# A change to a kernel

A Trainium2 kernel in raw Bass. Each change is traced through the code before it is run; then its result is given, and at the end why.

## The inputs

From the reference program:

~~~python
kernel_name = 'mk_xattn_seq_d1_seqx_r2_8eb94e'
_drawn_inputs = setup_inputs
def setup_inputs(seed: int=0):
    np.random.seed(seed)
    _w = jnp.asarray
    def _rec_inputs():
        import jax
        import jax.numpy as jnp
        _rk = jax.random.key(seed)
        x = -0.000125 + 0.9999 * jax.random.normal(jax.random.fold_in(_rk, 1), (16, 256, 1024), jnp.float32)
        _lenS = 256 - jax.random.randint(jax.random.fold_in(_rk, 7), (16,), 0, max(1, 256 // 4) + 1, jnp.int32)
        _lenS2 = 256 - jax.random.randint(jax.random.fold_in(_rk, 8), (16,), 0, max(1, 256 // 4) + 1, jnp.int32)
        _ctx_1024P = jax.random.normal(jax.random.fold_in(_rk, 11), (16, 16, 512), jnp.float32)
        _ctx_1024c = jax.random.dirichlet(jax.random.fold_in(_rk, 511), 0.3 * jnp.ones((16,), jnp.float32), (16, 256))
        _ctx_1024t = jnp.einsum('bsk,bkd->bsd', _ctx_1024c, _ctx_1024P)
        _ctx_1024t = _ctx_1024t * jax.lax.rsqrt(jnp.mean(jnp.square(_ctx_1024t)) + 1e-12) * 0.953939
        ctx_1024 = 4.13588e-05 + 0.999923 * (_ctx_1024t + 0.3 * jax.random.normal(jax.random.fold_in(_rk, 611), (16, 256, 512), jnp.float32))
        return (x, ctx_1024)
    x, ctx_1024 = _rec_inputs()
    def _L0_xattn_setup():
        import jax, jax.numpy as jnp
        import numpy as np
        EPS = 1e-06
        def _rmsnorm(x, w):
            var = jnp.mean(jnp.square(x), axis=-1, keepdims=True)
            return x * jax.lax.rsqrt(var + EPS) * w
        key = jax.random.key(seed)
        ks = jax.random.split(key, 6)
        B, N, M = (4, 2048, 1024)
        d_model, memory_dim = (1024, 512)
        hidden_states = jax.random.normal(ks[0], (B, N, d_model), dtype=jnp.float32)
        memory = jax.random.normal(ks[1], (B, M, memory_dim), dtype=jnp.float32)
        W_mem = jax.random.normal(ks[2], (d_model, memory_dim), dtype=jnp.float32) / np.sqrt(memory_dim)
        W_gate = jax.random.normal(ks[3], (d_model, 2 * d_model), dtype=jnp.float32) / np.sqrt(2 * d_model)
        b_gate = jax.random.normal(ks[4], (d_model,), dtype=jnp.float32) * 0.01
        norm_w = jnp.ones((d_model,), dtype=jnp.float32)
        return {'hidden_states': hidden_states, 'memory': memory, 'W_mem': W_mem, 'W_gate': W_gate, 'b_gate': b_gate, 'norm_w': norm_w}
    _L0_xattn_all = _L0_xattn_setup()
    _L0_xattn_in = {k: v for k, v in _L0_xattn_all.items() if k in ('W_mem', 'W_gate', 'b_gate', 'norm_w')}
    del _L0_xattn_all
    return {'x': x, 'ctx_1024': ctx_1024, 'L0_xattn_W_mem': _L0_xattn_in['W_mem'], 'L0_xattn_W_gate': _L0_xattn_in['W_gate'], 'L0_xattn_b_gate': _L0_xattn_in['b_gate'], 'L0_xattn_norm_w': _L0_xattn_in['norm_w']}
def setup_inputs(seed=0):
    import zlib
    import numpy as np
    out = dict(_drawn_inputs(seed))
    spreads = {'L0_xattn_norm_w': (1.0, 0.2)}
    factors = {'L0_xattn_b_gate': 50.264}
    for name, (base, spread) in spreads.items():
        noise = np.random.default_rng([zlib.crc32(name.encode()), seed]).standard_normal(out[name].shape)
        drawn = base * np.exp(spread * noise) if base else spread * noise
        out[name] = jnp.asarray(drawn.astype(out[name].dtype))
    for name, factor in factors.items():
        out[name] = (out[name] * factor).astype(out[name].dtype)
    return out
~~~

## The kernel

This version passes the check below. Parts that the changes do not touch are left out, as marked.

~~~python
from contextlib import ExitStack
import concourse.bass as bass
from concourse import mybir
F32 = mybir.dt.float32
F32R = mybir.dt.float32r
ACT = mybir.ActivationFunctionType
ALU = mybir.AluOpType
AX = mybir.AxisListType
PART = 128
BLK = 32
QUADS = PART // BLK
BANK = 512
EPS = 1e-6
def build(nc, x, ctx_in, w_mem, w_gate, b_gate, norm_w, out):
    B, N, D = x.shape
    M, E = ctx_in.shape[1:]
    NB, MB = N // PART, M // PART
    KD, KE = D // PART, E // PART
    HALVES = D // BANK
    DQ, EQ = D // QUADS, E // QUADS
    SCALE = 1.0 / float(D) ** 0.5
    DMA = 16
    with ExitStack() as ctx:
        def sem(name):
            return ctx.enter_context(nc.semaphore(name))
        def const(name, shape, dtype):
            return ctx.enter_context(nc.sbuf_tensor(name, shape, dtype))
        wt_h, wt_l = (const(f"wt_{s}", [PART, KE, D], F32R) for s in "hl")
        k_h, k_l = (const(f"k_{s}", [PART, KE, D], F32R) for s in "hl")
        g1_h = const("g1_h", [PART, KD, D], F32R)
# ... lines 31 to 37 stand in the diff
        def at(name, shape, dtype, mem, kb):
            return nc.alloc_sbuf_tensor_at(name, shape, dtype, offset=nc.lookup_mloc(mem).addr + kb * KB)
        norm = at("norm", [PART, D], F32, norm_mem, 0)
        g1_l = at("g1_l", [PART, KD, D], F32R, g1_l_mem, 0)
        wn_h = at("wn_h", [PART, KD, E], F32R, g1_l_mem, 0)
        wn_l = at("wn_l", [PART, KD, E], F32R, g1_l_mem, 16)
# ... lines 44 to 48 left out
        g2_l = at("g2_l", [PART, 2, 4, DQ], F32R, work, 24)
        ct_h = at("ct_h", [PART, KE, M], F32R, work, 32)
        ct_l = at("ct_l", [PART, KE, M], F32R, work, 36)
        pt_h = at("pt_h", [PART, KD, M], F32R, work, 32)
        pt_l = at("pt_l", [PART, KD, M], F32R, work, 40)
        pt32 = at("pt32", [PART, KD, M], F32, work, 40)
# ... lines 55 to 60 stand in the diff
        gate = at("gate", [PART, D], F32, work, 56)
        stage = at("stage", [PART, D], F32, work, 60)
        turned = at("turned", [PART, D], F32, work, 64)
        ring = [stage] + [at(f"ring{i}", [PART, D], F32, work, 48 + 4 * (i - 1)) for i in range(1, 4)]
        turned_bufs = [turned, at("turned_b", [PART, D], F32, norm_mem, 0),
# ... lines 66 to 68 left out
        meansq, guarded, rstd = stat[:, 8:8 + NB], stat[:, 10:10 + NB], stat[:, 12:12 + NB]
        minus_half, eps = stat[:, 14:15], stat[:, 15:16]
        half_sq = stat[:, 16:16 + HALVES]
        psum = ctx.enter_context(nc.psum_tensor("psum", [PART, 8, BANK], F32))
        def bank(i):
# ... lines 74 to 89 stand in the diff
        cn_high, cn_ready = sem("cn_high"), sem("cn_ready")
        p_mm, p_high, p_ready = sem("p_mm"), sem("p_high"), sem("p_ready")
        p_turned = sem("p_turned")
        pt_high, pt_ready = sem("pt_high"), sem("pt_ready")
# ... lines 94 to 108 stand in the diff
        pos = {item: n for n, item in enumerate(items)}
# ... lines 110 to 122 stand in the diff
            return mat[rows0:rows0 + n_rows, col0:col0 + n_cols].rearrange("(i c) f -> c i f", c=BLK)
        def on_stage(stage_buf, q, i_count):
            return stage_buf[BLK * q:BLK * q + BLK, :].rearrange("c (i f) -> c i f", i=i_count)
        def load_item(sp, n):
            kind, i = items[n]
            buf, done = ring[n % 4], ring_in[n % 4]
            for q in range(QUADS):
                if kind == "wn":
                    r0 = DQ * q + BLK * 2 * i
                    sp.dma_start(buf[BLK * q:BLK * q + BLK, :].rearrange("r (k e) -> r k e", k=2),
                                 w_mem[r0:r0 + 2 * BLK, :].rearrange("(k r) e -> r k e", k=2)).then_inc(done, DMA)
                elif kind in ("g1", "g2"):
                    g, h = g_piece(kind, i)
                    col = (D if kind == "g2" else 0) + DQ * q + PART * h
                    sp.dma_start(on_stage(buf, q, 8), blocks(w_gate, 256 * g, 256, col, PART)).then_inc(done, DMA)
                elif kind == "wt":
                    sp.dma_start(on_stage(buf, q, 8), blocks(w_mem, 256 * i, 256, EQ * q, EQ)).then_inc(done, DMA)
                elif kind == "ct":
                    sp.dma_start(on_stage(buf, q, 8), blocks(ctx_in[0], 0, M, EQ * q, EQ)).then_inc(done, DMA)
                else:
                    sp.dma_start(on_stage(buf, q, 4),
                                 blocks(x[0], PART * i, PART, DQ * q, DQ)).then_inc(done, DMA)
        def g_piece(kind, i):
            return (i // 2, i % 2) if kind == "g2" else (i % 4, i // 4)
        def turn_views(src, dst, i_count):
# ... lines 148 to 153 stand in the diff
            if kind == "wn":
                return (ring[n % 4][:, :].rearrange("p (k e) -> p k e", k=2),
                        wn_h[:, 2 * i:2 * i + 2, :], wn_l[:, 2 * i:2 * i + 2, :])
            if kind == "xt":
                v = src[:, :].rearrange("p (k n) -> p k n", k=KD)
# ... lines 159 to 167 left out
                return v, ct_h[:, :, :], ct_l[:, :, :]
            g, h = g_piece(kind, i)
            return (v, g1_h[:, 4 * h:4 * h + 4, 256 * g:256 * g + 256],
                    g1_l[:, 4 * h:4 * h + 4, 256 * g:256 * g + 256])
        def p_tile(t):
# ... lines 173 to 178 stand in the diff
        BLOCKS_BEFORE = NB * B - 1
        block = ctx.enter_context(nc.Block())
        @block.sync
# ... lines 182 to 241 stand in the diff
                             ).then_inc(out_done[NB - 1], DMA)
            for nb in range(NB):
# ... lines 244 to 255 stand in the diff
                    pool.wait_ge(item_h, n + 1)
                    if item[0] == "g1":
# ... lines 258 to 263 stand in the diff
                    pool.tensor_tensor(guarded[:, nb:nb + 1], meansq[:, nb:nb + 1], eps,
                                       ALU.add).then_inc(guarded_done, 1)
                    pool.wait_ge(guarded_done, done)
                    pool.tensor_tensor(rstd[:, nb:nb + 1], guarded[:, nb:nb + 1], minus_half,
                                       ALU.pow).then_inc(rstd_ready, 1)
# ... lines 269 to 273 left out
            pool.tensor_tensor(half_sq[:, 0:1], half_sq[:, 0:1], eps, ALU.add).then_inc(guarded_done, 1)
            pool.wait_ge(guarded_done, BLOCKS_BEFORE + 1)
            pool.wait_ge(sq_done, BLOCKS_BEFORE + 2)
            pool.tensor_tensor(guarded[:, 1:2], half_sq[:, 0:1], half_sq[:, 1:2], ALU.add).then_inc(guarded_done, 1)
            pool.wait_ge(guarded_done, BLOCKS_BEFORE + 2)
            pool.tensor_tensor(rstd[:, 1:2], guarded[:, 1:2], minus_half, ALU.pow).then_inc(rstd_ready, 1)
        @block.scalar
        def _(act):
            def copy(dst, src):
                return nc.scalar.activation(dst, src, ACT.Copy)
            def item(n):
                kind, i = items[n]
# ... lines 286 to 296 stand in the diff
                     psum[:, 4 * (g % 2):4 * (g % 2) + 4, 0:DQ]).then_inc(k_high, 1)
            for n in range(n_before_k):
                item(n)
                if items[n] in K_PARTS:
                    k_part(K_PARTS[items[n]])
            for i in range(4):
                item(pos["g1", i])
            k_part(3)
            def square(b, nb):
                act.wait_ge(f_ready, 2 * b + nb + 1)
                nc.scalar.activation(turned[:, :], xrow[nb][:, :], ACT.Square, scale=SCALE,
# ... lines 308 to 324 stand in the diff
                                         scale=SCALE, accum_out=rowsum[:, nb:nb + 1]).then_inc(exp_done, 1)
                act.wait_ge(s_mm, b + 1)
# ... lines 327 to 334 stand in the diff
                         bank(6 + i)).then_inc(tt_high, 1)
                if not last:
                    act.wait_ge(xt_used, b + 1)
                    for nb in range(NB):
                        act.wait_ge(xs_moved, 2 * b + nb + 1)
                        copy(xt_h[:, :, PART * nb:PART * nb + PART],
                             turned[:, :].rearrange("p (k n) -> p k n", k=KD)).then_inc(xt_high, 1)
                    act.wait_ge(cs_moved, b + 1)
                    act.wait_ge(m_mm, b + 1)
                    copy(ct_h[:, :, :], turned[:, :].rearrange("p (k n) -> p k n", k=KE)).then_inc(ct_high, 1)
                for nb in range(NB - 1 if last else NB):
                    done = 2 * b + nb + 1
                    act.wait_ge(z_ready, done)
                    nc.scalar.activation(gate[:, :], gate[:, :], ACT.Tanh, scale=0.5).then_inc(tanh_done, 1)
                    if nb == 0:
                        square(b, 0)
# ... lines 351 to 358 left out
            def square_half(half):
                act.wait_ge(f_ready, BLOCKS_BEFORE + half + 1)
# ... lines 361 to 368 left out
        def _(dve):
            def low(dst, src, high):
                return nc.vector.tensor_tensor(dst, src, high.bitcast(F32), ALU.subtract)
            def turn(n):
                kind, i = items[n]
                dve.wait_ge(ring_in[n % 4], ring_count(n))
                before = [m for m in range(n) if items[m][0] != "wn" and turned_buf(m) == turned_buf(n)]
# ... lines 376 to 389 stand in the diff
                low(k_l[:, :, cols], psum[:, 4 * (g % 2):4 * (g % 2) + 4, 0:DQ], k_h[:, :, cols]).then_inc(k_ready, 1)
            turn(0)
            for n in range(n_before_k):
                if n + 1 < n_before_k and items[n + 1][0] != "wn":
                    turn(n + 1)
                if items[n] not in POOL_ITEMS:
                    cut(n)
                if items[n] in K_PARTS:
                    k_part(K_PARTS[items[n]])
            for i in range(4):
                turn(pos["g1", i])
# ... lines 401 to 408 stand in the diff
                                               ALU.mult, ALU.mult).then_inc(row_ready, 1)
            def turn_p(b, mb):
                tile = psum[:, 4 * mb:4 * mb + 2, :].rearrange("p j (k q c) -> p (j k) q c", q=QUADS, c=BLK)
                for qm in range(QUADS):
                    col = PART * mb + BLK * qm
                    for q in range(QUADS):
# ... lines 415 to 444 stand in the diff
                nc.vector.tensor_scalar(negmax, rowmax, -SCALE, None, ALU.mult).then_inc(negmax_done, 1)
                dve.wait_ge(exp_done, 2 * b + 2)
                nc.vector.reciprocal(rowinv, rowsum).then_inc(inv_done, 1)
                dve.wait_ge(inv_done, b + 1)
# ... lines 449 to 464 stand in the diff
                        for n in (-2, -1):
                            dve.wait_ge(*is_cut(len(items) + n))
                    else:
                        dve.wait_ge(ct_ready, b)
                    turn_x(0)
                for i in range(2):
                    dve.wait_ge(tt_high, 2 * b + i + 1)
                    rows = slice(2 * i, 2 * i + 2)
                    low(ctt_l[:, rows, :].rearrange("p j n -> p (j n)"), bank(6 + i),
                        ctt_h[:, rows, :].rearrange("p j n -> p (j n)")).then_inc(tt_ready, 1)
                if not last:
                    for nb in range(NB):
                        if nb == 1:
                            dve.wait_ge(xt_ready, 2 * b + 1)
                            turn_x(1)
                        dve.wait_ge(xt_high, 2 * b + nb + 1)
                        cols = slice(PART * nb, PART * nb + PART)
                        low(xt_l[:, :, cols], turned[:, :].rearrange("p (k n) -> p k n", k=KD),
# ... lines 483 to 489 stand in the diff
                        ct_h[:, :, :]).then_inc(ct_ready, 1)
                if first:
                    dve.wait_ge(consts_in, 2 * DMA)
                for nb in range(NB - 1 if last else NB):
                    done = 2 * b + nb + 1
                    dve.wait_ge(gate_mm, done)
                    if nb == 1:
                        dve.wait_ge(f_ready, done - 1)
                    nc.vector.tensor_tensor(gate[:, :], psum[:, 2 * nb:2 * nb + 2, :].rearrange("p h c -> p (h c)"),
                                            bias[:, :], ALU.add).then_inc(z_ready, 1)
                    if nb == 1:
                        scale_rows(b, 0)
                    dve.wait_ge(tanh_done, done)
# ... lines 503 to 512 stand in the diff
            batch(B - 1, False, True)
            nb = NB - 1
            def add_bias(half):
                dve.wait_ge(gate_mm, BLOCKS_BEFORE + half + 1)
                nc.vector.tensor_tensor(stage[:, HALF[half]], bank(2 * nb + half), bias[:, HALF[half]],
                                        ALU.add).then_inc(z_ready, 1)
            def gated_sum(half):
                count = BLOCKS_BEFORE + half + 1
                dve.wait_ge(tanh_done, count)
                nc.vector.scalar_tensor_tensor(stage[:, HALF[half]], stage[:, HALF[half]], 1.0,
                                               bank(4 + 2 * nb + half), ALU.add, ALU.mult).then_inc(gm_ready, 1)
                dve.wait_ge(gm_ready, count)
                dve.wait_ge(xrow_in[nb], DMA * B)
                nc.vector.scalar_tensor_tensor(xrow[nb][:, HALF[half]], stage[:, HALF[half]], 0.5,
                                               xrow[nb][:, HALF[half]], ALU.mult, ALU.add).then_inc(f_ready, 1)
            dve.wait_ge(cn_ready, B)
# ... lines 529 to 533 left out
            dve.wait_ge(rstd_ready, NB * B)
            for half in range(HALVES):
                nc.vector.scalar_tensor_tensor(xrow[nb][:, HALF[half]], xrow[nb][:, HALF[half]], rstd[:, nb:nb + 1],
                                               norm[:, HALF[half]], ALU.mult, ALU.mult).then_inc(row_ready, 1)
        @block.tensor
        def _(pe):
            def product(tiles, pairs, start=True, stop=True):
                last = [None] * len(tiles)
                for i, ((ah, al), moving) in enumerate(pairs):
# ... lines 543 to 545 left out
                    for t, (tile, (mh, ml)) in enumerate(zip(tiles, moving)):
                        last[t] = nc.tensor.matmul(tile, al, mh, start=False, stop=stop and i == len(pairs) - 1)
                return last
            for g in range(4):
                if g >= 2:
# ... lines 551 to 559 stand in the diff
                            cols = slice(PART * e, PART * e + PART)
                            last = product([psum[:, 4 * (g % 2) + e, 0:DQ]],
                                           [((wn_h[:, kd, cols], wn_l[:, kd, cols]),
                                             [(g2_h[:, h, n, :], g2_l[:, h, n, :])])],
                                           start=kd == 0, stop=kd == KD - 1)
                    last[0].then_inc(g2_used, 1)
            def batch(b, first, last_batch):
                if first:
                    pe.wait_ge(*is_cut(pos["ct", 0]))
                else:
                    pe.wait_ge(ct_ready, b)
                for mb in range(MB):
                    if first:
                        pe.wait_ge(k_ready, 3 + mb)
                    elif mb == 0:
                        pe.wait_ge(z_ready, 2 * b - 1)
                    else:
                        pe.wait_ge(gm_ready, 2 * b - 1)
                    rows = slice(PART * mb, PART * mb + PART)
                    tiles = [bank(p_tile(2 * mb + j)[2]) for j in range(2)]
                    for last in product(tiles, [((ct_h[:, k, rows], ct_l[:, k, rows]),
                                                 [(wt_h[:, k, cols], wt_l[:, k, cols]) for cols in HALF])
                                                for k in range(KE)]):
                        last.then_inc(p_mm, 1)
                def gate_x(nb, k0, k1):
                    rows = slice(PART * nb, PART * nb + PART)
                    return product([bank(2 * nb), bank(2 * nb + 1)],
                                   [((xt_h[:, k, rows], xt_l[:, k, rows]),
                                     [(g1_h[:, k, cols], g1_l[:, k, cols]) for cols in HALF])
                                    for k in range(k0, k1)], start=k0 == 0, stop=False)[-1]
                if first:
                    for i in range(4):
                        pe.wait_ge(*is_cut(pos["g1", i]))
                    pe.wait_ge(*is_cut(pos["xt", 1]))
                else:
                    pe.wait_ge(xt_ready, 2 * b)
                    pe.wait_ge(z_ready, 2 * b)
                gate_x(1, 0, 4)
                if first:
                    for i in range(4, 8):
# ... lines 600 to 629 stand in the diff
                    last = product([bank(6 + j // 2)[:, N * (j % 2):N * (j % 2) + N]],
                                   [((ctt_h[:, j, PART * mb:PART * mb + PART], ctt_l[:, j, PART * mb:PART * mb + PART]),
                                     [(at_h[:, mb, :], at_l[:, mb, :])]) for mb in range(MB)])
                    if j % 2:
                        last[0].then_inc(tt_mm, 1)
                def memory(nb):
# ... lines 636 to 638 left out
                    return product([bank(4 + 2 * nb), bank(5 + 2 * nb)],
                                   [((at_h[:, mb, rows], at_l[:, mb, rows]),
                                     [(p_natural(p_h, mb, half), p_natural(p_l, mb, half)) for half in range(HALVES)])
                                    for mb in range(MB)])[-1]
                def gate_m(nb, halves):
                    rows = slice(PART * nb, PART * nb + PART)
                    return product([bank(2 * nb + half) for half in halves],
# ... lines 646 to 651 stand in the diff
                    gate_m(0, (0, 1)).then_inc(gate_mm, 1)
                    gate_m(1, (0, 1)).then_inc(gate_mm, 1)
                else:
                    pe.wait_ge(tt_ready, 2 * b + 2)
# ... lines 656 to 678 left out
~~~

## The check

Each version is built for the chip and then run in the instruction-level simulator with its race detector on. The run must end, and the outputs must be finite and agree with the reference within bounds. A version can fail by a data race, a semaphore race, a deadlock, NaN or inf, wrong values, a read of memory that it has not written, or a refusal by the build. The simulator fills memory that was never written with NaN and refuses most reads of bytes that still belong to an earlier tile. The race detector takes semaphore waits and drains, with what follows from them, as order. Queue order serves between TensorE's matmuls and transposes, except in the row-tile case below; on another engine it does not order a compute instruction's write after an earlier compute instruction's read, whatever the distance. It also counts as data races, when nothing orders them, two engines on one PSUM bank and 32-partition quadrant, reads included; two matmuls from different row tiles of one tiling mode into one bank and quadrant; and two Pool instructions in which different Q7 cores both read or both write the same 16 partitions, the cores being counted from each operand's start partition. A wait on an engine's compute instruction covers its earlier compute instructions. Most reads of SBUF or PSUM bytes last written under another tensor's name are refused, padding included.

## Change 1, to the kernel above

~~~diff
--- before.py
+++ after.py
@@ -31,7 +31,6 @@
         g1_l_mem = const("g1_l_mem", [PART, KD * D], F32)
         bias = const("bias", [PART, D], F32)
         norm_mem = const("norm_mem", [PART, D], F32)
-        ident = const("ident", [PART, PART], F32)
         stat = const("stat", [PART, 32], F32)
         KB = 1024
         work = const("work", [PART, 68 * KB // 4], F32)
@@ -55,6 +54,7 @@
         prob = at("prob", [PART, NB, M], F32, work, 32)
         at_h = at("at_h", [PART, MB, N], F32R, work, 34)
         at_l = at("at_l", [PART, MB, N], F32R, work, 36)
+        at32 = at("at32", [PART, MB, N], F32, work, 36)
         ctt_h = at("ctt_h", [PART, KE, MB * PART], F32R, work, 40)
         ctt_l = at("ctt_l", [PART, KE, MB * PART], F32R, work, 44)
         xrow = [at(f"xrow{i}", [PART, D], F32, work, 48 + 4 * i) for i in range(NB)]
@@ -74,16 +74,18 @@
             return psum[:, i, :]
         ring_in = [sem(f"ring{i}_in") for i in range(4)]
         consts_in = sem("consts_in")
-        xs_in, cs_in, cn_in = sem("xs_in"), sem("cs_in"), sem("cn_in")
+        xs_in = [sem(f"xs{i}_in") for i in range(NB)]
+        cs_in, cn_in = sem("cs_in"), sem("cn_in")
         xrow_in = [sem(f"xrow{i}_in") for i in range(NB)]
         out_done = [sem(f"out{i}_done") for i in range(NB)]
-        ident_done = sem("ident_done")
+        consts_done = sem("consts_done")
         item_turned = sem("item_turned")
         item_h = sem("item_h")
         item_low = sem("item_low")
         item_low_pool = sem("item_low_pool")
         k_high, k_ready = sem("k_high"), sem("k_ready")
         g2_used = sem("g2_used")
+        half_turned, half_h, half_low = sem("half_turned"), sem("half_h"), sem("half_low")
         xs_moved, cs_moved = sem("xs_moved"), sem("cs_moved")
         xt_high, xt_ready, xt_used = sem("xt_high"), sem("xt_ready"), sem("xt_used")
         ct_high, ct_ready = sem("ct_high"), sem("ct_ready")
@@ -94,15 +96,15 @@
         s_mm = sem("s_mm")
         max_done, negmax_done = sem("max_done"), sem("negmax_done")
         exp_done, inv_done, prob_ready = sem("exp_done"), sem("inv_done"), sem("prob_ready")
-        at_mm, at_high, at_ready = sem("at_mm"), sem("at_high"), sem("at_ready")
+        at_turned, at_high, at_ready = sem("at_turned"), sem("at_high"), sem("at_ready")
         tt_mm, tt_high, tt_ready = sem("tt_mm"), sem("tt_high"), sem("tt_ready")
         m_mm, gate_mm = sem("m_mm"), sem("gate_mm")
         z_ready, tanh_done, gm_ready, f_ready = sem("z_ready"), sem("tanh_done"), sem("gm_ready"), sem("f_ready")
         sq_done, guarded_done, rstd_ready, row_ready = (sem("sq_done"), sem("guarded_done"), sem("rstd_ready"),
                                                        sem("row_ready"))
-        items = [("g2", 0), ("wn", 0), ("wn", 1), ("wn", 2), ("g2", 1), ("wn", 3)]
+        items = [("g2", 0), ("wn", 0), ("wn", 1), ("g2", 1), ("wn", 2), ("wn", 3)]
         for i in range(4):
-            items += [("wt", i), ("g2", i + 2)]
+            items += [("g2", i + 2), ("wt", i)]
         items += [("ct", 0), ("g2", 6), ("xt", 0), ("g2", 7), ("xt", 1)]
         n_before_k = len(items)
         items += [("g1", i) for i in range(8)]
@@ -110,13 +112,13 @@
         K_PARTS = {("g2", 2 * g + 3): g for g in range(3)}
         def turned_count(n):
             return sum(kind != "wn" for kind, _ in items[:n + 1])
-        POOL_ITEMS = {("wn", i) for i in range(1, 4)} | {("wt", i) for i in range(4)} | {("g1", i) for i in (1, 3, 5, 7)}
+        POOL_ITEMS = {("wn", i) for i in (2, 3)} | {("wt", i) for i in range(4)} | {("g1", i) for i in (1, 3, 4, 5)}
         def is_cut(n):
             by_pool = items[n] in POOL_ITEMS
             count = sum((item in POOL_ITEMS) == by_pool for item in items[:n + 1])
             return (item_low_pool if by_pool else item_low), count
         def turned_buf(n):
-            return (n - pos["g1", 4]) % 2 if n >= pos["g1", 4] else (turned_count(n) - turned_count(pos["g1", 0])) % 4
+            return turned_count(n) % 4
         def ring_count(n):
             return DMA * QUADS * (n // 4 + 1)
         def blocks(mat, rows0, n_rows, col0, n_cols):
@@ -148,6 +150,11 @@
             k = D // (i_count * BLK)
             return (src[:, :].rearrange("p (i k r) -> p k i r", i=i_count, k=k),
                     dst[:, :].rearrange("p (k i c) -> p k i c", k=k, i=i_count))
+        def halves(n, *views):
+            if n > 1:
+                return [(False, views)]
+            k = views[0].shape[1] // 2
+            return [(True, [v[:, :k] for v in views]), (False, [v[:, k:] for v in views])]
         def item_parts(n):
             kind, i = items[n]
             src = turned_bufs[turned_buf(n)]
@@ -173,6 +180,9 @@
             return t // 2, t % 2, (0, 1, 4, 5)[t]
         def p_cols(buf, mb, j):
             return buf[:, mb, BANK * j:BANK * j + BANK]
+        PT_PARTS = [(0, slice(0, KD)), (1, slice(0, KD // 2)), (1, slice(KD // 2, KD))]
+        def pt_part(buf, mb, chunks):
+            return buf[:, chunks, PART * mb:PART * mb + PART]
         def p_natural(buf, mb, half):
             return buf[:, mb, :].rearrange("p (k q r) -> p q k r", k=KD, q=QUADS)[:, 2 * half:2 * half + 2]
         HALF = [slice(BANK * half, BANK * half + BANK) for half in range(HALVES)]
@@ -182,60 +192,69 @@
         def _(sp):
             for n in range(4):
                 load_item(sp, n)
-            sp.dma_start(bias[:, :], b_gate.rearrange("(a d) -> a d", a=1).to_broadcast((PART, D))
-                         ).then_inc(consts_in, DMA)
             for n in range(4, len(items)):
                 if items[n - 4][0] == "wn":
                     sp.wait_ge(*is_cut(n - 4))
                 else:
                     sp.wait_ge(item_turned, turned_count(n - 4))
                 load_item(sp, n)
+            sp.dma_start(bias[:, :], b_gate.rearrange("(a d) -> a d", a=1).to_broadcast((PART, D))
+                         ).then_inc(consts_in, DMA)
             def load_c_rows(b, first):
                 if first:
                     sp.wait_ge(item_turned, turned_count(24))
                 else:
-                    sp.wait_ge(cs_moved, b)
+                    sp.wait_ge(xs_moved, 2 * b)
                 sp.dma_start(stage[:, :].rearrange("p (m e) -> p m e", m=MB),
                              ctx_in[bass.ds(b, 1)].rearrange("a (m p) e -> p (a m) e", p=PART)).then_inc(cn_in, DMA)
-            def load_x_rows(b, first):
+            def rows_of(array, b, nb):
+                return array[bass.ds(b, 1), PART * nb:PART * nb + PART, :].rearrange("a p d -> p (a d)")
+            def load_x_rows(b, nb):
+                sp.dma_start(xrow[nb][:, :], rows_of(x, b, nb)).then_inc(xrow_in[nb], DMA)
+            def store_rows(b, nb):
+                sp.wait_ge(row_ready, 2 * b + nb + 1)
+                sp.dma_start(rows_of(out, b, nb), xrow[nb][:, :]).then_inc(out_done[nb], DMA)
+            def batch(b, first):
                 for nb in range(NB):
-                    if first:
+                    if nb == 1:
+                        sp.wait_ge(cn_ready, b)
+                    elif first:
                         sp.wait_ge(item_turned, turned_count(len(items) - 1))
                     else:
-                        sp.wait_ge(out_done[nb], DMA * b)
-                    sp.dma_start(xrow[nb][:, :],
-                                 x[bass.ds(b, 1), PART * nb:PART * nb + PART, :].rearrange("a p d -> p (a d)")
-                                 ).then_inc(xrow_in[nb], DMA)
-            def store_rows(b, n_blocks=NB):
-                for nb in range(n_blocks):
-                    sp.wait_ge(row_ready, 2 * b + nb + 1)
-                    sp.dma_start(out[bass.ds(b, 1), PART * nb:PART * nb + PART, :].rearrange("a p d -> p (a d)"),
-                                 xrow[nb][:, :]).then_inc(out_done[nb], DMA)
+                        sp.wait_ge(f_ready, 2 * (b - 1))
+                    for q in range(QUADS):
+                        sp.dma_start(on_stage((gate, stage)[nb], q, 4),
+                                     x[bass.ds(b, 1), PART * nb:PART * nb + PART, DQ * q:DQ * q + DQ].rearrange(
+                                         "a (i c) f -> c (a i) f", c=BLK)).then_inc(xs_in[nb], DMA)
+                if not first:
+                    store_rows(b - 2, 1)
+                sp.wait_ge(xs_moved, 2 * b - 1)
+                for q in range(QUADS):
+                    sp.dma_start(on_stage(gate, q, 8),
+                                 ctx_in[bass.ds(b, 1), :, EQ * q:EQ * q + EQ].rearrange(
+                                     "a (i c) f -> c (a i) f", c=BLK)).then_inc(cs_in, DMA)
+                if not first:
+                    sp.wait_ge(out_done[1], DMA * (b - 1))
+                load_c_rows(b, False)
+                store_rows(b - 1, 0)
+                if not first:
+                    load_x_rows(b - 1, 1)
+                sp.wait_ge(out_done[0], DMA * b)
+                load_x_rows(b, 0)
             for n in (-2, -1):
                 sp.wait_ge(*is_cut(len(items) + n))
             sp.dma_start(norm[:, :], norm_w.rearrange("(a d) -> a d", a=1).to_broadcast((PART, D))
                          ).then_inc(consts_in, DMA)
             load_c_rows(0, True)
-            load_x_rows(0, True)
-            with sp.Fori(1, B) as b:
-                for nb in range(NB):
-                    if nb == 0:
-                        sp.wait_ge(cn_ready, b)
-                    else:
-                        sp.wait_ge(xs_moved, 2 * b - 1)
-                    for q in range(QUADS):
-                        sp.dma_start(on_stage(stage, q, 4),
-                                     x[bass.ds(b, 1), PART * nb:PART * nb + PART, DQ * q:DQ * q + DQ].rearrange(
-                                         "a (i c) f -> c (a i) f", c=BLK)).then_inc(xs_in, DMA)
-                sp.wait_ge(xs_moved, 2 * b)
-                for q in range(QUADS):
-                    sp.dma_start(on_stage(stage, q, 8),
-                                 ctx_in[bass.ds(b, 1), :, EQ * q:EQ * q + EQ].rearrange(
-                                     "a (i c) f -> c (a i) f", c=BLK)).then_inc(cs_in, DMA)
-                load_c_rows(b, False)
-                store_rows(b - 1)
-                load_x_rows(b, False)
-            store_rows(B - 1, NB - 1)
+            for nb in range(NB):
+                load_x_rows(0, nb)
+            batch(1, True)
+            with sp.Fori(2, B) as b:
+                batch(b, False)
+            store_rows(B - 2, 1)
+            sp.wait_ge(out_done[1], DMA * (B - 1))
+            load_x_rows(B - 1, 1)
+            store_rows(B - 1, 0)
             for half in range(HALVES):
                 sp.wait_ge(row_ready, BLOCKS_BEFORE + half + 1)
                 sp.dma_start(out[B - 1, N - PART:N, HALF[half]], xrow[NB - 1][:, HALF[half]]
@@ -244,12 +263,9 @@
                 sp.wait_ge(out_done[nb], DMA * (B + nb * (HALVES - 1)))
         @block.gpsimd
         def _(pool):
-            pool.memset(ident[:, :], 0.0).then_inc(ident_done, 1)
-            pool.memset(minus_half, -0.5).then_inc(ident_done, 1)
-            pool.memset(eps, EPS).then_inc(ident_done, 1)
-            pool.wait_ge(ident_done, 3)
-            pool.affine_select(out=ident[:, :], in_=ident[:, :], compare_op=ALU.not_equal, fill=1.0, base=0,
-                               pattern=[[-1, PART]], channel_multiplier=1).then_inc(ident_done, 1)
+            pool.memset(minus_half, -0.5).then_inc(consts_done, 1)
+            pool.memset(eps, EPS).then_inc(consts_done, 1)
+            pool.wait_ge(consts_done, 2)
             for n, item in enumerate(items):
                 if item in POOL_ITEMS:
                     src, high, lo = item_parts(n)
@@ -258,6 +274,11 @@
                         pool.wait_ge(g2_used, 8)
                     pool.tensor_tensor(lo, src, high.bitcast(F32), ALU.subtract).then_inc(item_low_pool, 1)
             def batch(b, n_blocks=NB):
+                pool.wait_ge(cn_high, b + 1)
+                pool.tensor_tensor(ctt_l[:, :, :].rearrange("p j (m c) -> p j m c", m=MB),
+                                   stage[:, :].rearrange("p (m j c) -> p j m c", m=MB, j=KE),
+                                   ctt_h[:, :, :].rearrange("p j (m c) -> p j m c", m=MB).bitcast(F32),
+                                   ALU.subtract).then_inc(cn_ready, 1)
                 for nb in range(n_blocks):
                     done = 2 * b + nb + 1
                     pool.wait_ge(sq_done, done)
@@ -286,11 +307,14 @@
                 src, high, _ = item_parts(n)
                 if kind == "wn":
                     act.wait_ge(ring_in[n % 4], ring_count(n))
-                else:
+                elif n > 1:
                     act.wait_ge(item_turned, turned_count(n))
                 if kind == "g2" and i >= 2:
                     act.wait_ge(g2_used, i - 1)
-                copy(high, src).then_inc(item_h, 1)
+                for is_half, (high_part, src_part) in halves(n, high, src):
+                    if n == 0:
+                        act.wait_ge(half_turned if is_half else item_turned, 1)
+                    copy(high_part, src_part).then_inc(half_h if is_half else item_h, 1)
             def k_part(g):
                 act.wait_ge(g2_used, 2 * g + 2)
                 copy(k_h[:, :, DQ * g:DQ * g + DQ],
@@ -308,17 +332,17 @@
                                      accum_out=meansq[:, nb:nb + 1]).then_inc(sq_done, 1)
             def batch(b, first, last):
                 for t in range(4):
-                    if t == 2 and not first:
-                        square(b - 1, 1)
                     mb, j, bk = p_tile(t)
                     act.wait_ge(p_mm, 4 * b + t + 1)
                     copy(p_cols(p_h, mb, j), bank(bk)).then_inc(p_high, 1)
-                    if first and t % 2:
-                        for i in (4, 5) if t == 1 else (6, 7):
+                    if first and t == 1:
+                        for i in range(4, 8):
                             item(pos["g1", i])
-                act.wait_ge(p_turned, 2 * b + 2)
-                for j in range(2):
-                    copy(pt_h[:, 4 * j:4 * j + 4, :], pt32[:, 4 * j:4 * j + 4, :]).then_inc(pt_high, 1)
+                for mb, chunks in PT_PARTS:
+                    act.wait_ge(p_turned, 2 * b + mb + 1)
+                    copy(pt_part(pt_h, mb, chunks), pt_part(pt32, mb, chunks)).then_inc(pt_high, 1)
+                if not first:
+                    square(b - 1, 1)
                 act.wait_ge(negmax_done, b + 1)
                 for nb in range(NB):
                     nc.scalar.activation(prob[:, nb, :], psum[:, 6 + nb, 0:M], ACT.Exp, bias=negmax[:, nb:nb + 1],
@@ -327,8 +351,8 @@
                 act.wait_ge(cn_in, DMA * (b + 1))
                 copy(ctt_h[:, :, :].rearrange("p j (m c) -> p j m c", m=MB),
                      stage[:, :].rearrange("p (m j c) -> p j m c", m=MB, j=KE)).then_inc(cn_high, 1)
-                act.wait_ge(at_mm, b + 1)
-                copy(at_h[:, :, :].rearrange("p m n -> p (m n)"), bank(4)).then_inc(at_high, 1)
+                act.wait_ge(at_turned, b + 1)
+                copy(at_h[:, :, :], at32[:, :, :]).then_inc(at_high, 1)
                 for i in range(2):
                     act.wait_ge(tt_mm, 2 * b + i + 1)
                     copy(ctt_h[:, 2 * i:2 * i + 2, :].rearrange("p j n -> p (j n)"),
@@ -376,14 +400,16 @@
                 if before:
                     dve.wait_ge(*is_cut(before[-1]))
                 src, dst = turn_views(ring[n % 4], turned_bufs[turned_buf(n)], 4 if kind == "xt" else 8)
-                nc.vector.transpose(dst, src).then_inc(item_turned, 1)
+                for is_half, (dst_part, src_part) in halves(n, dst, src):
+                    nc.vector.transpose(dst_part, src_part).then_inc(half_turned if is_half else item_turned, 1)
             def cut(n):
                 kind, i = items[n]
                 src, high, lo = item_parts(n)
-                dve.wait_ge(item_h, n + 1)
                 if kind == "g1":
                     dve.wait_ge(g2_used, 8)
-                low(lo, src, high).then_inc(item_low, 1)
+                for is_half, (lo_part, src_part, high_part) in halves(n, lo, src, high):
+                    dve.wait_ge(half_h if is_half else item_h, n + 1)
+                    low(lo_part, src_part, high_part).then_inc(half_low if is_half else item_low, 1)
             def k_part(g):
                 dve.wait_ge(k_high, g + 1)
                 cols = slice(DQ * g, DQ * g + DQ)
@@ -401,8 +427,6 @@
             cut(pos["g1", 0])
             k_part(3)
             cut(pos["g1", 2])
-            turn(pos["g1", 4])
-            turn(pos["g1", 5])
             def scale_rows(b, nb):
                 dve.wait_ge(rstd_ready, 2 * b + nb + 1)
                 nc.vector.scalar_tensor_tensor(xrow[nb][:, :], xrow[nb][:, :], rstd[:, nb:nb + 1], norm[:, :],
@@ -415,30 +439,46 @@
                         last = nc.vector.transpose(pt32[BLK * q:BLK * q + BLK, :, col:col + BLK],
                                                    tile[BLK * qm:BLK * qm + BLK, :, q, :])
                 last.then_inc(p_turned, 1)
+            def turn_a():
+                for qn in range(QUADS):
+                    for q in range(QUADS):
+                        last = nc.vector.transpose(
+                            at32.rearrange("p m (n q c) -> p n m q c", q=QUADS, c=BLK)[BLK * q:BLK * q + BLK, :, :, qn, :],
+                            prob.rearrange("p n (m q c) -> p n m q c", q=QUADS, c=BLK)[BLK * qn:BLK * qn + BLK, :, :, q, :])
+                last.then_inc(at_turned, 1)
+            def add_rows(b, nb):
+                dve.wait_ge(gm_ready, 2 * b + nb + 1)
+                dve.wait_ge(xrow_in[nb], DMA * (b + 1))
+                nc.vector.scalar_tensor_tensor(xrow[nb][:, :], gate[:, :], 0.5, xrow[nb][:, :],
+                                               ALU.mult, ALU.add).then_inc(f_ready, 1)
             def cut_p(b, mb):
                 for t in (2 * mb, 2 * mb + 1):
                     j, bk = p_tile(t)[1:]
                     low(p_cols(p_l, mb, j), bank(bk), p_cols(p_h, mb, j)).then_inc(p_ready, 1)
+            def cut_pt(b, part):
+                mb, chunks = PT_PARTS[part]
+                dve.wait_ge(pt_high, len(PT_PARTS) * b + part + 1)
+                low(pt_part(pt_l, mb, chunks), pt_part(pt32, mb, chunks), pt_part(pt_h, mb, chunks)
+                    ).then_inc(pt_ready, 1)
             def batch(b, first, last):
                 if first:
-                    cut(pos["g1", 4])
-                    turn(pos["g1", 6])
-                    turn(pos["g1", 7])
+                    for i in range(4):
+                        turn(pos["g1", 4 + i])
                     cut(pos["g1", 6])
-                    for i in range(4):
+                    cut(pos["g1", 7])
+                    for i in (2, 3, 6, 7):
                         dve.wait_ge(*is_cut(pos["g1", i]))
-                for mb in range(MB):
-                    dve.wait_ge(p_high, 4 * b + 2 * mb + 2)
-                    turn_p(b, mb)
-                    if mb == 0:
-                        cut_p(b, 0)
+                dve.wait_ge(p_high, 4 * b + 2)
+                turn_p(b, 0)
+                cut_p(b, 0)
+                cut_pt(b, 0)
+                dve.wait_ge(p_high, 4 * b + 4)
+                turn_p(b, 1)
+                cut_pt(b, 1)
+                cut_pt(b, 2)
+                cut_p(b, 1)
                 if not first:
-                    scale_rows(b - 1, 1)
-                for j in range(2):
-                    dve.wait_ge(pt_high, 2 * b + j + 1)
-                    k = slice(4 * j, 4 * j + 4)
-                    low(pt_l[:, k, :], pt32[:, k, :], pt_h[:, k, :]).then_inc(pt_ready, 1)
-                cut_p(b, 1)
+                    add_rows(b - 1, 1)
                 dve.wait_ge(s_mm, b + 1)
                 nc.vector.tensor_reduce(rowmax, psum[:, 6:8, 0:M], AX.X, ALU.max).then_inc(max_done, 1)
                 dve.wait_ge(max_done, b + 1)
@@ -449,16 +489,15 @@
                 for nb in range(NB):
                     nc.vector.tensor_scalar(prob[:, nb, :], prob[:, nb, :], rowinv[:, nb:nb + 1], None,
                                             ALU.mult).then_inc(prob_ready, 1)
-                dve.wait_ge(cn_high, b + 1)
-                low(ctt_l[:, :, :].rearrange("p j (m c) -> p j m c", m=MB),
-                    stage[:, :].rearrange("p (m j c) -> p j m c", m=MB, j=KE),
-                    ctt_h[:, :, :].rearrange("p j (m c) -> p j m c", m=MB)).then_inc(cn_ready, 1)
+                dve.wait_ge(prob_ready, 2 * b + 2)
+                turn_a()
                 dve.wait_ge(at_high, b + 1)
-                low(at_l[:, :, :].rearrange("p m n -> p (m n)"), bank(4),
-                    at_h[:, :, :].rearrange("p m n -> p (m n)")).then_inc(at_ready, 1)
+                low(at_l[:, :, :], at32[:, :, :], at_h[:, :, :]).then_inc(at_ready, 1)
+                if not first:
+                    scale_rows(b - 1, 1)
                 def turn_x(nb):
-                    dve.wait_ge(xs_in, DMA * QUADS * (2 * b + nb + 1))
-                    src, dst = turn_views(stage, turned, 4)
+                    dve.wait_ge(xs_in[nb], DMA * QUADS * (b + 1))
+                    src, dst = turn_views((gate, stage)[nb], turned, 4)
                     nc.vector.transpose(dst, src).then_inc(xs_moved, 1)
                 if not last:
                     if first:
@@ -483,7 +522,7 @@
                             xt_h[:, :, cols]).then_inc(xt_ready, 1)
                     dve.wait_ge(xt_ready, 2 * b + 2)
                     dve.wait_ge(cs_in, DMA * QUADS * (b + 1))
-                    src, dst = turn_views(stage, turned, 8)
+                    src, dst = turn_views(gate, turned, 8)
                     nc.vector.transpose(dst, src).then_inc(cs_moved, 1)
                     dve.wait_ge(ct_high, b + 1)
                     low(ct_l[:, :, :], turned[:, :].rearrange("p (k n) -> p k n", k=KE),
@@ -503,10 +542,8 @@
                     nc.vector.scalar_tensor_tensor(
                         gate[:, :], gate[:, :], 1.0, psum[:, 4 + 2 * nb:6 + 2 * nb, :].rearrange("p h c -> p (h c)"),
                         ALU.add, ALU.mult).then_inc(gm_ready, 1)
-                    dve.wait_ge(gm_ready, done)
-                    dve.wait_ge(xrow_in[nb], DMA * (b + 1))
-                    nc.vector.scalar_tensor_tensor(xrow[nb][:, :], gate[:, :], 0.5, xrow[nb][:, :],
-                                                   ALU.mult, ALU.add).then_inc(f_ready, 1)
+                    if nb == 0:
+                        add_rows(b, 0)
             batch(0, True, False)
             with dve.Fori(1, B - 1) as b:
                 batch(b, False, False)
@@ -551,9 +588,12 @@
                     pe.wait_ge(k_ready, g - 1)
                 for h in range(2):
                     for n in range(4):
-                        if n == 0:
+                        first_piece = g == 0 and h == 0
+                        if n == (1 if first_piece else 0):
                             pe.wait_ge(*is_cut(pos["g2", 2 * g + h]))
-                        if g == 0 and n % 2 == 0:
+                        if first_piece and n == 0:
+                            pe.wait_ge(half_low, 2)
+                        elif g == 0 and (n % 2 == 0 or n == 1 and first_piece):
                             pe.wait_ge(*is_cut(pos["wn", (4 * h + n) // 2]))
                         kd = 4 * h + n
                         for e in range(KE):
@@ -600,30 +640,20 @@
                         pe.wait_ge(*is_cut(pos["g1", i]))
                 gate_x(1, 4, KD)
                 pe.wait_ge(p_ready, 4 * b + 2)
-                c1, c2, c3 = (5, 7, KD) if first else (3, 6, KD)
-                gate_x(0, 0, c1)
+                before_s = 4 if first else 2
+                gate_x(0, 0, before_s)
                 if not first:
                     pe.wait_ge(gm_ready, 2 * b)
                 for k in range(KD):
                     if k % 4 == 0:
-                        pe.wait_ge(pt_ready, 2 * b + k // 4 + 1)
+                        pe.wait_ge(pt_ready, len(PT_PARTS) * b + k // 4 + 2)
                     for nb in range(NB):
                         rows = slice(PART * nb, PART * nb + PART)
                         last = product([psum[:, 6 + nb, 0:M]],
                                        [((xt_h[:, k, rows], xt_l[:, k, rows]), [(pt_h[:, k, :], pt_l[:, k, :])])],
                                        start=k == 0, stop=k == KD - 1)
                 last[0].then_inc(s_mm, 1)
-                gate_x(0, c1, c2)
-                pe.wait_ge(prob_ready, 2 * b + 2)
-                pe.wait_ge(p_ready, 4 * b + 4)
-                if first:
-                    pe.wait_ge(ident_done, 4)
-                for mb in range(MB):
-                    for nb in range(NB):
-                        last = nc.tensor.transpose(bank(4)[:, N * mb + PART * nb:N * mb + PART * nb + PART],
-                                                   prob[:, nb, PART * mb:PART * mb + PART], ident[:, :])
-                last.then_inc(at_mm, 1)
-                gate_x(0, c2, c3).then_inc(xt_used, 1)
+                gate_x(0, before_s, KD).then_inc(xt_used, 1)
                 pe.wait_ge(cn_ready, b + 1)
                 pe.wait_ge(at_ready, b + 1)
                 for j in range(KE):
@@ -646,6 +676,7 @@
                                    [((ctt_h[:, j, rows], ctt_l[:, j, rows]),
                                      [(k_h[:, j, HALF[half]], k_l[:, j, HALF[half]]) for half in halves])
                                     for j in range(KE)], start=False)[-1]
+                pe.wait_ge(p_ready, 4 * b + 4)
                 memory(0)
                 if not last_batch:
                     memory(1).then_inc(m_mm, 1)
~~~

### Trace

1. Hunks in order.
- Memory: `ident` is dropped; `at32` is added at work 36 KB, the bytes of `at_l`.
- Semaphores: `xs_in` becomes two; `consts_done`, `half_turned`, `half_h`, `half_low` and `at_turned` appear; `ident_done` and `at_mm` go.
- Items: `items` is reordered. `POOL_ITEMS` now has g1 1, 3, 4, 5 and wn 2, 3. `turned_buf` becomes `turned_count(n) % 4` for all n. `halves` and `PT_PARTS` are new.
- SP: the bias load moves later, x rows alternate between `gate` and `stage`, context blocks go to `gate`, and row stores are delayed.
- Pool: the constants are rebuilt and the `ctt_l` subtraction arrives.
- ACT: halves for items 0 and 1, square(b-1, 1) moved, `at_h` read from `at32`.
- DVE: halves, g1 4..7 turned in batch 0, `turn_a`, `add_rows`, `cut_pt`.
- PE: half waits, gate_x split points, transposes through bank 4 removed, `p_ready` wait moved.

2. Item numbers by hand: 0 g2_0, 1 wn_0, 2 wn_1, 3 g2_1, 4 wn_2, 5 wn_3, 6 g2_2, 7 wt_0, 8 g2_3, 9 wt_1, 10 g2_4, 11 wt_2, 12 g2_5, 13 wt_3, 14 ct, 15 g2_6, 16 xt_0, 17 g2_7, 18 xt_1, then g1_0..7 at 19..26. There are 27 items. `turned_count(19)` = 20 - 4 = 16.

3. Do the half counts agree? DVE turn(0) raises `half_turned` to 1, then `item_turned` to 1. ACT item(0) waits for each and raises `half_h` to 1 and `item_h` to 1; item(1) brings both to 2. DVE cut(0) and cut(1) wait for 1 and 2 and raise `half_low` to 2. PE's first matmul group, kd 0, waits `half_low` 2. Its operands are chunk 0 of g2_0 (first half, chunks 0 and 1) and chunk 0 of wn_0. At n = 1 PE waits for the full g2_0 and wn_0, and at n = 2 for wn_1. Piece h = 1 waits for g2_1, wn_2 and wn_3. The counts hold.

4. Turned buffers for g1: counts 16..23 give g1_0→0, 1→1, 2→2, 3→3, 4→0, 5→1, 6→2, 7→3. `turned_bufs` begins `[turned, at("turned_b", [PART, D], F32, norm_mem, 0),`; entries 2 and 3 are left out. The waits `for i in (2, 3, 6, 7)` in DVE batch 0 name exactly the users of entries 2 and 3 before `pt32` is written. That fits, though the addresses are not printed.

5. Who reads entry 1, and who overwrites it? g1_5 is item 24, `turned_count` 21, buffer 1, hence the bytes of `norm_mem`. It is in `POOL_ITEMS`, so Pool reads `src` there in `pool.tensor_tensor(lo, src, high.bitcast(F32), ALU.subtract)` and raises `item_low_pool`. The overwriter is SP's `sp.dma_start(norm[:, :], norm_w...)` into the same bytes.
Its guard is `for n in (-2, -1): sp.wait_ge(*is_cut(len(items) + n))`, meaning items 25 and 26, g1_6 and g1_7. Neither is in the new `POOL_ITEMS`, so both waits are on `item_low`, raised by DVE. Before the change g1_7 was a Pool item and used buffer 1, so the second wait covered Pool's g1_5. Now nothing in the guard names `item_low_pool`.

6. Does some chain bring Pool's g1_5 read before those DVE increments?
- DVE cut(g1_7) waits `item_h` 27, from ACT.
- ACT item(g1_7) waits `item_turned`, from DVE, and has no Pool wait.
- DVE turn(g1_7) waits for the last earlier user of buffer 3, g1_3. That is Pool's work, but it comes ahead of g1_4 and g1_5 in Pool's queue. turn(g1_6) waits for g1_2 (DVE), turn(g1_5) for g1_1 (Pool), turn(g1_4) for g1_0 (DVE).
- `g2_used` 8 comes from PE, whose g2 products consume no g1 items.
- SP's load loop stops at items[22]; its ring waits are on `item_turned` or wn cuts. None reach Pool's g1_5.
So SP's knowledge of Pool ends at g1_3. After that Pool still has two whole 1024-column subtractions, g1_4 and g1_5. DVE meanwhile does cut(g1_6) and cut(g1_7) on its own. The norm DMA can therefore write `norm_mem` while Pool reads it: an unordered write after read.

7. Is the same hole open at `turned`? g1_4 is read by Pool from buffer 0, and DVE's `turn_x(0)` writes `turned` after the same two now-DVE waits. Here DVE has already waited `s_mm` 1, and PE reaches that only after waiting for g1 4..7, Pool's included. That one is ordered. SP has no PE wait before the norm load, so step 6 stands.

8. `gate` for x block 0 of batch 1: ring3 is at 56 KB, last item 23, and SP waits for the last `item_turned`. For batch 2 it waits `f_ready` 2, which add_rows(0, 1) gives in DVE batch 1; its xrow1 load for batch 0 was issued at the start. `stage` waits `cn_ready` b, now Pool's, and Pool's subtraction follows ACT's `cn_high`. The waits progress.

9. Late stores: in SP batch 2, `store_rows(0, 1)` needs `row_ready` 2, from scale_rows(0, 1) in DVE batch 1, which needs square(0, 1) after the pt copies. Pool handles `sq_done` 2 before `cn_high` 2, in the order in which ACT produces them. No cycle appears.

10. `turn_a`: `prob` rows move in 32-partition blocks, input and output both [32, 2, 2, 32], after `prob_ready` 2b+2. `at32` occupies 36 to 38 KB and is then overwritten in place by `at_l` after `at_high`. ACT's read is covered by that wait, and the input and output of the subtraction are element-aligned. Pool's new subtraction touches SBUF only, as the Trainium skill's PSUM page demands of GpSimd.

11. Weighing: the counts, the gate and stage reuse and the Pool operands close. The norm load over `turned_b` does not: its guard follows item positions while g1_7, which it names, moved to another engine's semaphore. No wait orders it on any schedule, so a detector working from semaphore order should report it early in the run, before any value is compared. The forecast is a data race between SP's norm DMA and Pool's g1_5 subtraction.

Verdict before the run: it fails with a data race (chance of passing: 5 in 100).

### Result

The version failed with a data race.

~~~text
RaceCondition: Single-core race (core 0)
WRITE(norm_49) without proper synchronization with prior op READ(turned_b_78) which is Pool instruction #17, but this WRITE is only synchronized with Pool instructions through #15. The current op is SDMA packets on HWDGE queue of SP (qSPDynamicHW) engines 0,1,2,3,4,5,6,7,8,9,10,11,12,13,14,15 (#109 on engine 0).
Prior Instruction I-398 :  PL TensorTensor wait:S[g2_used]>=8 out=[dt.float32r@g1_l_50_set+4352:[[8192, 128], [1024, 4], [1, 256]]] in=[dt.float32@turned_b_78_set:[[1024, 128], [1, 1024]], dt.float32@g1_h_set+4352:[[8192, 128], [1024, 4], [1, 256]]] op=AluOpType.subtract  update:S[item_low_pool]++1
Current Instruction I-218 :  SP DMACopy wait:S[item_low]>=17 out=[dt.float32@norm_49_set:[[1024, 128], [1, 1024]]] in=[dt.float32@in_L0_xattn_norm_w_set:[[0, 128], [1, 1024]]] queue=qSPDynamicHW mode=Copy oob_is_err=True cce_op=AluOpType.bypass single_packet=False ant_dge_precooked=True  update:S[consts_in]+=16
~~~

## Trying a fix

Step 6 found this fault. The output offset 4352 is 4 * 1024 + 256, so the read, Pool instruction #17, is the g1_5 cut; SP's `item_low` >= 17 counts DVE cuts only. The repair needs `item_low_pool` >= 10 before the norm DMA, which `is_cut` of item 24 gives.

~~~diff
--- before.py
+++ after.py
@@ -242,5 +242,5 @@
                 sp.wait_ge(out_done[0], DMA * b)
                 load_x_rows(b, 0)
-            for n in (-2, -1):
+            for n in (-3, -1):
                 sp.wait_ge(*is_cut(len(items) + n))
             sp.dma_start(norm[:, :], norm_w.rearrange("(a d) -> a d", a=1).to_broadcast((PART, D))
~~~

`len(items) - 3` is g1_5, the tenth and last Pool item, so SP now waits for Pool's last read of `turned_b`. The wait on item 26 still asks for all 17 DVE cuts and so includes item 25. Pool's g1_5 needs only earlier loads, turns and ACT's copy, none behind the norm DMA, so no cycle arises. DVE's twin loop is already ordered through `s_mm`. The main risk is a later fault in the reordered batches that this early stop hid. Chance of passing: 84 in 100.

The patched version passed the check.

The run confirms that SP's wait on Pool's g1_5 cut orders the norm load; the patched version was not run on a chip. It cures the fault and keeps the change, but the norm load and the row loads behind it can no longer overlap that cut. The forecast's "needs only" is false: Pool also has `pool.wait_ge(g2_used, 8)`, from PE, which hangs on no norm load either. DVE's twin guard still names g1_6 and g1_7 and could name g1_4.

## Why change 1 failed

A write over reused bytes has to wait for their last reader on another engine, on a semaphore that this reader raises or one that follows from it. The rule comes from the check's race detector, which takes semaphore waits as order. Before the change g1_7 was a Pool item, so SP's wait for it came after g1_5 in Pool's queue.

A chip has the same hole: the Trainium skill's overview page calls the engines independent unless a semaphore joins them. An early norm load would spoil g1_5's low part (not run).

The trace in hindsight. Steps 5 and 6 decided it and hold: the guard names two DVE items, and no chain from them reaches Pool's g1_5. Step 4 rested on the left-out entries 2 and 3 of `turned_bufs`, and said so. Step 7's closing of `turned` is supported by the code: `s_mm` follows PE's waits for g1 4 to 7, and the patched version passed with that DVE guard untouched. Steps 8 to 10 stay code arguments; the patched version passed with those parts as they were.

To carry over. When a change moves work items between engines or re-maps their buffers, recompute every guard written by item position: find the last reader of the reused bytes and check that the wait is on that reader's own semaphore or follows from it.
